# A change to a kernel

A Trainium2 kernel in raw Bass. Each change is traced through the code before it is run; then its result is given, and at the end why.

## The inputs

From the reference program:

~~~python
kernel_name = 'mk_gnn_resnorm_d2_gnn_r32_81ebd7'
~~~

The reference program's inputs, by name, type and shape:

~~~text
x: float32 [3125, 256]
src: int32 [53125]
dst: int32 [53125]
edge_attr_64: float32 [53125, 64]
edge_weight: float32 [53125]
L0_gnn_W1: float32 [256, 256]
L0_gnn_b1: float32 [256]
L0_gnn_W2: float32 [256, 256]
L0_gnn_b2: float32 [256]
L1_gnn_eps: float32 []
L1_gnn_ee_w1: float32 [64, 256]
L1_gnn_ee_b1: float32 [256]
L1_gnn_ee_w2: float32 [256, 256]
L1_gnn_ee_b2: float32 [256]
L1_gnn_w1: float32 [256, 1024]
L1_gnn_b1: float32 [1024]
L1_gnn_g1: float32 [1024]
L1_gnn_be1: float32 [1024]
L1_gnn_w2: float32 [1024, 1024]
L1_gnn_b2: float32 [1024]
L1_gnn_g2: float32 [1024]
L1_gnn_be2: float32 [1024]
L1_gnn_w3: float32 [1024, 256]
L1_gnn_b3: float32 [256]
L1_gnn_bn_g: float32 [256]
L1_gnn_bn_b: float32 [256]
~~~

## The kernel

This version passes the check below. Parts that the changes do not touch are left out, as marked.

~~~python
from contextlib import ExitStack
import concourse.bass as bass
from concourse import mybir
F32 = mybir.dt.float32
F32R = mybir.dt.float32r
I32 = mybir.dt.int32
ALU = mybir.AluOpType
ACT = mybir.ActivationFunctionType
AX_X = mybir.AxisListType.X
N, E, D, ED, H = 3125, 53125, 256, 64, 1024
P = 128
BLOCKS = -(-N // P)
TILES = E // N
# ... lines 14 to 17 left out
EDGES = [1, 4]
PAIRS = [(0, 2), (2, 2), (4, 2), (6, 2), (8, 2), (10, 2), (12, 2), (14, 2), (16, 1)]
NP = len(PAIRS)
# ... lines 21 to 23 left out
ABSENT_BLOCKS = 4
# ... lines 25 to 28 left out
AHEAD = 4
ENDING = 3
CHUNKS = [(0, 6), (6, 6), (12, 5)]
KD = D // 128
KH = H // 128
ROWS, LOW = 33, 32
LN_EPS = 1e-5
NORM_EPS = 1e-12
SLOPE = 0.2
SUMS = 10
def wait(eng, sem, value):
# ... lines 40 to 45 stand in the diff
        self.edge = edge
        self.steps = [(-1, TILES - edge, edge), (0, 0, 4)] + [(0, j, m) for j, m in PAIRS[2:]] + [(1, 0, edge)]
        self.slot = [0]
# ... lines 49 to 60 stand in the diff
        made = 0
        for group in OH_FIRST:
            first, last = OH_GROUPS[group]
            made += sum(sum_inc_at(1, n) for n in range(first, last + 1))
            if first <= c <= last:
                return made
    def fills(self, p, j):
        early = j < LAST_TILES or j >= TILES - self.edge
        return p + 1 if early else p
    def row_free(self, p, k):
        if p == 0:
# ... lines 72 to 78 stand in the diff
        if isinstance(q, int) and q == 0:
            return 0
        if k < 2:
            return SUMS * (q - 1) + 2
        if PAIRS[k][0] + PAIRS[k][1] <= TILES - self.edge:
            return SUMS * (q - 1) + k + 1
        return SUMS * q + 1
OH_SLOTS = TILES + 2 * EDGES[-1]
OH_GROUPS = [(0, 0), (1, 1), (2, 3), (4, 5), (6, 8), (9, 9)]
# ... lines 88 to 101 left out
def equal(dve, out_, lanes, which, m):
    for i in range(m):
        ins = dve.tensor_scalar(out_[:, i, :], lanes, which[:, i:i + 1], None, ALU.is_equal)
    return ins
# ... lines 106 to 110 left out
    first = 1 if isinstance(b, int) and b == 0 else 0
    last = LAST_PAIRS if is_last(b) else SUMS
    return [c for c in range(first, last)]
def exists(b):
    return not isinstance(b, int) or 0 <= b < BLOCKS
# ... lines 116 to 121 left out
def block_at(p):
    return BLOCKS - 1 if isinstance(p, int) and p == 0 else p - 1
def sum_steps_at(p):
    first = 1 if isinstance(p, int) and p == 1 else 0
    last = LAST_PAIRS if isinstance(p, int) and p == 0 else SUMS
    return [c for c in range(first, last)]
def sum_inc_at(p, c):
    if isinstance(p, int) and p == 1 and c == 1:
        return 2
    if isinstance(p, int) and p == 0 and c == LAST_PAIRS - 1:
        return SUMS - c
    return 1
def gnn_program(nc, x, xT, src, dst, weight, attrT, w1T, w2T, bias01, bias02, eps_in, ee_w1, ee_b1row, ee_b1,
# ... lines 135 to 139 left out
    with ExitStack() as keep:
# ... lines 141 to 147 left out
        rel = sb("rel", [P, BLOCKS, TILES], F32)
        lane = sb("lane", [P, ABSENT_BLOCKS * P], F32)
# ... lines 150 to 157 left out
        with ExitStack() as ca:
# ... lines 159 to 162 left out
            oh = sb("oh", [P, OH_SLOTS, P], F32R)
# ... lines 164 to 174 left out
            with ExitStack() as ci:
# ... lines 176 to 179 left out
                bad = sb("bad", [P, len(EDGES), BLOCKS, TILES], F32, ci)
# ... lines 181 to 280 left out
            def after(eng, counter, b, n):
                made, at = counter(b)
                if exists(b):
                    wait(eng, made, at + n)
# ... lines 285 to 300 left out
            def tile_cols(n, j, m=1):
                return bass.ds(n * TILES + j, m)
# ... lines 303 to 317 left out
            def counted_tile(path, n):
# ... lines 319 to 321 left out
                ahead = early_tiles(path, 0)
                n -= len(behind)
                return (0, n == 0, n == len(ahead) - 1) + ahead[n]
        with ExitStack() as cb:
            def s2(name, shape, dt):
                return sb(name, shape, dt, cb)
            def m2(name):
                return sem(name)
# ... lines 330 to 349 left out
            grow = s2("grow", [P, TILES, 2 * D], F32R)
# ... lines 351 to 370 left out
            hbx = s2("hbx", [P, D], F32)
            assert nc.sbuf_base <= stores_base
            ps_s = psum("ps_s", [P, 512], cb)
            ps_z = [psum(f"ps_z{n}", [P, 2, 512], cb) for n in range(2)]
            ps_tr = psum("ps_tr", [128, 2, 512], cb)
            ps_y = psum("ps_y", [P, 512], cb)
            consts2, norms_in = m2("consts2"), m2("norms_in")
            bias_in = [m2(f"bias_in{layer}") for layer in range(3)]
            w_high, w_copied, w_ready = m2("w_high"), m2("w_copied"), m2("w_ready")
            prep2 = m2("prep2")
            z_open = [[m2(f"z_open{n}_{half}") for half in range(2)] for n in range(2)]
            y_open = m2("y_open")
            banks_written = m2("banks_written")
            rebased = m2("rebased")
            last_high = m2("last_high")
            split_high = [m2(f"split_high{n}") for n in range(2)]
            idx2_ready = [m2(f"idx2_ready{c}") for c in range(3)]
            got = [m2(f"got{j}") for j in range(TILES)]
            hb_in, x1_in, x1_last_in = m2("hb_in"), m2("x1_in"), m2("x1_last_in")
# ... lines 390 to 395 stand in the diff
            ln = [m2(f"ln{n}") for n in range(2)]
            std = [m2(f"std{n}") for n in range(2)]
            zn_ready = [[m2(f"zn_ready{n}_{half}") for half in range(2)] for n in range(2)]
            turned2 = [m2(f"turned2_{n}") for n in range(2)]
            relu_out = [m2(f"relu_out{n}") for n in range(2)]
            a_ready = [m2(f"a_ready{n}") for n in range(2)]
            y_done = m2("y_done")
            fin = m2("fin")
            fstd = m2("fstd")
            out_stored = m2("out_stored")
# ... lines 406 to 410 left out
            LAST_SUM = SUMS - 1
# ... lines 412 to 418 left out
            LAYER_1, LAYER_2 = 2 * KD, 2 * (KD + KH)
# ... lines 420 to 423 left out
            def flat(part, half):
                if len(part.shape) == 3:
                    part = part.rearrange("p a b -> p (a b)")
# ... lines 427 to 454 left out
        def _(sp):
# ... lines 456 to 802 left out
        def _(pe):
# ... lines 804 to 818 left out
            def add_tile(bank, j, slot, start, stop):
                pe.matmul(ps_sum[bank][:, :], oh[:, slot, :], msg[:, j, 0, :], start=start, stop=False,
                          skip_group_check=True)
                return pe.matmul(ps_sum[bank][:, :], oh[:, slot, :], msg[:, j, 1, :], start=False, stop=stop,
                                 skip_group_check=True)
# ... lines 824 to 859 left out
            def products(path, b, part, tile=None):
# ... lines 861 to 891 left out
                else:
# ... lines 893 to 901 left out
                    elif k == 0:
                        pe.matmul(edge_bank(b)[:, 0:D], ones0[:, :], bias1[:, :], start=True, stop=False,
                                  skip_group_check=True)
# ... lines 905 to 954 left out
            def general_program():
                pe.wait_ge(bias0_ready, 2)
                pe.wait_ge(prep, 3)
                pe.matmul(ps_sum[0][:, 0:D], zero_oh[:, :], r0[:, :], start=True, stop=True,
                          skip_group_check=True).then_inc(summed, NP)
                def general_block(b):
                    wait(pe, s_ready, b)
                    pe.matmul(ps_sum[0][:, 0:D], zero_oh[:, :], r0[:, :], start=True, stop=False,
                              skip_group_check=True)
                    pe.matmul(ps_sum[0][:, D:2 * D], zero_oh[:, :], r0[:, :], start=False, stop=False,
                              skip_group_check=True)
# ... lines 966 to 980 left out
            def second_stage():
                def add_absent(p):
                    pe.wait_ge(counts_copied, 4)
                    for n in range(ABSENT_BLOCKS):
# ... lines 985 to 987 left out
                        if p == 1:
                            mm = pe.matmul(ps_s[:, :], counts[p][:, n * P:(n + 1) * P], row, start=False, stop=False,
                                           skip_group_check=True)
                            continue
                        for half in range(2):
                            mm = pe.matmul(ps_s[:, 0:D], counts[p][:, n * P:(n + 1) * P],
                                           row[:, half * D:(half + 1) * D], start=False,
                                           stop=n == ABSENT_BLOCKS - 1 and half == 1, skip_group_check=True)
                    mm.then_inc(absent_added, 1)
                def copy_highs(first, end):
                    for m in range(first, end):
                        piece_at, half = half_of(m)
                        pe.wait_ge(w_high, piece_at + 1)
                        wait(pe, w_ready, half_bank_free(m))
                        if m == FIRST_HALVES + 3:
                            pe.wait_ge(relu_out[0], 2)
                        pe.matmul(half_bank(m), ident_r[:, :], flat(pieces[piece_at][1], half), start=True, stop=True,
                                  skip_group_check=True).then_inc(w_copied, 1)
                def enter(made):
                    pe.wait_ge(*made)
                    pe.wait_ge(prep2, 3)
                    for bank in [ps_z[layer][:, n, :] for layer in range(2) for n in range(2)] + [ps_y[:, :]]:
                        for half in range(2):
                            mm = pe.matmul(bank[:, half * D:(half + 1) * D], zero2[:, :], lane[:, 0:D], start=half == 0,
                                           stop=half == 1, skip_group_check=True)
                    mm.then_inc(banks_written, 1)
# ... lines 1014 to 1019 stand in the diff
                        pe.wait_ge(got[j], 16)
                        for half in range(2):
                            mm = pe.matmul(ps_s[:, 0:D], oh[:, path.slot[c] + j - j0, :],
                                           grow[:, j, half * D:(half + 1) * D],
                                           start=c == 1 and j == j0 and half == 0, stop=False, skip_group_check=True)
                    if c == 1:
                        mm.then_inc(sum_done, 2)
                    elif c > 1:
                        mm.then_inc(sum_done, 1)
                    else:
# ... lines 1030 to 1045 stand in the diff
                    pe.wait_ge(h_ready, b + 1)
                    wait(pe, relu_out[0 if path.skewed else 1], 2 * b)
                    for k in range(KD):
                        mm = pe.transpose(ps_tr[:, 0, k * P:(k + 1) * P], h[:, k * 128:(k + 1) * 128], ident[:, :])
                    mm.then_inc(h_turned, 1)
                def three(acc, left, right, stop):
                    for a, b in ((0, 0), (0, 1), (1, 0)):
                        mm = pe.matmul(acc, left[a], right[b], start=False, stop=stop and a == 1,
                                       skip_group_check=True)
                    return mm
                def layer1(b, n):
# ... lines 1057 to 1059 left out
                    cols = slice(n * 512, (n + 1) * 512)
# ... lines 1061 to 1075 left out
                def layer2_with(b, n, w, first, end):
                    cols = slice(n * 512, (n + 1) * 512)
                    if w is w2_high:
                        if first == 0:
                            pe.wait_ge(z_open[1][n], b + 1)
                        for k in range(first, end):
                            if k % 4 == 0:
                                pe.wait_ge(a_ready[0], 2 * b + k // 4 + 1)
                            for a in range(2):
                                pe.matmul(ps_z[1][:, n, :], a1[:, a, k, :], w[:, k, cols], start=False, stop=False,
                                          skip_group_check=True)
# ... lines 1087 to 1092 left out
                def layer3(b, half):
# ... lines 1094 to 1096 left out
                    for k in range(half * KH // 2, (half + 1) * KH // 2):
                        mm = three(ps_y[:, 0:D], [a_of(1, b)[:, a, k, :] for a in range(2)],
                                   [w[:, k, :] for w in (w3_high, w3_low)], k == KH - 1)
                    if half == 1:
                        mm.then_inc(y_done, 1)
# ... lines 1102 to 1114 left out
                        mm = pe.transpose(ps_tr[:, half, c * P:(c + 1) * P], zn[:, k * 128:(k + 1) * 128],
                                          ident[:, :])
                    mm.then_inc(turned2[layer], 1)
# ... lines 1118 to 1124 stand in the diff
                    pe.wait_ge(prep2, 3)
                    copy_highs(0, 2)
                    for c in (1, 2, 3, 0):
# ... lines 1128 to 1133 left out
                    pe.wait_ge(w_ready, LAYER_1 - 1)
                    layer1(0, 0)
                    copy_highs(6, 7)
                    pe.wait_ge(w_ready, LAYER_1)
                    layer1(0, 1)
                    copy_highs(7, 9)
                    for c in path.ahead[0:2]:
                        near_step(path, 1, c)
                    turn_z(path, 0, 0, 0)
                    pe.wait_ge(w_ready, 6)
                    turn_z(path, 0, 0, 1)
                    copy_highs(9, 11)
                    for c in path.ahead[2:]:
# ... lines 1147 to 1156 left out
                    pe.wait_ge(w_ready, FIRST_HALVES)
# ... lines 1158 to 1163 left out
                    pe.wait_ge(w_ready, FIRST_HALVES + KH // 2)
                def late_iteration(path, i):
# ... lines 1166 to 1170 left out
                    if i == 1:
                        pe.wait_ge(w_ready, LAYER_2)
# ... lines 1173 to 1181 left out
                    if i == 1:
                        pe.wait_ge(w_ready, HALVES)
# ... lines 1184 to 1202 left out
                def last_blocks(path):
# ... lines 1204 to 1227 left out
                    mm.then_inc(y_done, 1)
# ... lines 1229 to 1236 left out
                def general_program():
                    enter((dd, DD * BLOCKS))
                    pe.wait_ge(w_ready, N_SPLIT)
                    pe.matmul(ps_s[:, 0:D], zero2[:, :], lane[:, 0:D], start=True, stop=True,
                              skip_group_check=True).then_inc(sum_done, NP)
                    def general_block(b):
                        wait(pe, h_ready, b)
# ... lines 1244 to 1247 left out
                        with pe.Fori(0, BLOCKS) as n:
                            q = b * BLOCKS + n
                            for k, (j0, m) in enumerate(PAIRS):
                                pe.wait_ge(oh2_ready, NP * q + k + 1)
# ... lines 1252 to 1279 left out
        def _(act):
# ... lines 1281 to 1325 left out
            def read_counts(chain, first, bank):
                cols = slice(first * P, (first + 2) * P)
                act.activation(counts[chain][:, cols], bank[:, D:2 * D], ACT.Copy).then_inc(counts_copied, 1)
                if chain == 1:
# ... lines 1330 to 1332 left out
                    ins.then_inc(counts_cleared, 1)
# ... lines 1334 to 1344 left out
            def target_one_hot(path, n):
                b, j = counted_tile(path, n)[3:]
                span = -1 if b == BLOCKS - 2 else 0
                act.wait_ge(source_ready, n + 1)
                act.activation(squares[:, 0:P], lane[:, (1 - span) * P:(2 - span) * P], ACT.Square,
                               bias=rel_columns[:, b * TILES + j:b * TILES + j + 1], scale=-1.0).then_inc(squared, 1)
# ... lines 1351 to 1354 left out
            def last_one_hots(path, c):
                last, n = BLOCKS - 1, c - LAST_OH
                span, j0, m = path.steps[c]
                lanes = lane[:, (1 - span) * P:(2 - span) * P]
                wait(act, last_oh, n)
                for j in range(m):
                    at = last * TILES + j0 + j
                    act.activation(sq[:, j * P:(j + 1) * P], lanes, ACT.Square, bias=rel_columns[:, at:at + 1],
                                   scale=-1.0).then_inc(last_squared, 1)
                act.wait_ge(last_squared, m * (n + 1))
                act.wait_ge(summed, SUMS * (last - 1) + c + 1)
                act.activation(oh[:, path.slot[c]:path.slot[c] + m, :].rearrange("p j n -> p (j n)"), sq[:, 0:m * P],
                               ACT.Relu, bias=ones_c[:, :], scale=-1.0).then_inc(last_oh, 1)
# ... lines 1368 to 1401 left out
            def near_program(path):
# ... lines 1403 to 1414 left out
                act.activation(ident_r[:, :], ident[:, :], ACT.Copy).then_inc(prep2, 3)
# ... lines 1416 to 1445 left out
            def second_stage():
# ... lines 1447 to 1451 left out
                def open_z(layer, b, n):
                    wait(act, zn_ready[layer][n], b)
                    source = (bias_0, bias_12)[layer]
                    act.activation(ps_z[layer][:, n, :], source[:, n * 512:(n + 1) * 512], ACT.Copy)\
                       .then_inc(z_open[layer][n], 1)
# ... lines 1457 to 1462 stand in the diff
                    act.activation(hT[:, 0, :], ps_tr[:, 0, 0:KD * P], ACT.Copy).then_inc(hT_high, 1)
                def deviation(layer, b):
                    act.wait_ge(ln[layer], LN * b + 3)
                    act.activation(mv[layer][:, 2:3], mv[layer][:, 1:2], ACT.Sqrt, bias=ln_eps[:, :])\
                       .then_inc(std[layer], 1)
                def normalize(layer, b, free=None):
# ... lines 1469 to 1475 left out
                    act.activation(zn[:, 0:512], z_of(layer, b)[:, 0, :], ACT.Identity,
                                   bias=mv[layer][:, 4:5], scale=mv[layer][:, 3:4]).then_inc(zn_ready[layer][0], 1)
                def relu_two(layer, b, half, first):
# ... lines 1479 to 1483 left out
                    for c in range(first, first + 2):
                        k = 4 * half + c
                        ins = act.activation(aF[layer][:, k, :], ps_tr[:, half, c * P:(c + 1) * P], ACT.Relu,
                                             bias=bb[:, k:k + 1], scale=gg[:, k:k + 1])
                    if first == 2:
                        ins.then_inc(relu_out[layer], 1)
# ... lines 1490 to 1496 left out
                def iteration(i):
                    if exists(i - 2):
                        finish_std(i - 2, 0)
                    if exists(i - 1):
                        open_y(i - 1)
                    if exists(i):
# ... lines 1503 to 1508 stand in the diff
                        if exists(i):
                            open_z(1, i, 0)
                        relu_two(1, i - 1, 0, 0)
# ... lines 1512 to 1525 left out
                            open_z(0, i + 1, 0)
                            open_z(0, i + 1, 1)
                def late_iteration(i):
# ... lines 1529 to 1534 stand in the diff
                    relu(1, i - 1, 0)
                    deviation(0, i)
                    normalize(0, i)
# ... lines 1538 to 1548 left out
                def last_relu():
                    def high_quarter(quarter):
                        ks = slice(2 * quarter, 2 * quarter + 2)
                        act.wait_ge(relu_out[1], 2 * LAST + quarter + 1)
                        act.activation(a2[:, 0, ks, :], aF[1][:, ks, :], ACT.Copy).then_inc(last_high, 1)
                    act.wait_ge(z_done[1], 2 * BLOCKS)
                    for k in range(KH):
                        if k % 4 == 0:
                            act.wait_ge(turned2[1], 2 * LAST + k // 4 + 1)
                        ins = act.activation(aF[1][:, k, :], ps_tr[:, k // 4, (k % 4) * P:(k % 4 + 1) * P], ACT.Relu,
                                             bias=be2[:, k:k + 1], scale=g2[:, k:k + 1])
                        if k % 2 == 1:
                            ins.then_inc(relu_out[1], 1)
# ... lines 1562 to 1591 left out
                def first_block():
                    act.wait_ge(bias_in[0], 64)
                    act.wait_ge(w_ready, 1)
                    open_z(0, 0, 0)
                    act.wait_ge(w_ready, 2)
# ... lines 1597 to 1602 left out
                    act.wait_ge(w_ready, 7)
# ... lines 1604 to 1608 left out
                    act.wait_ge(w_ready, FIRST_HALVES)
# ... lines 1610 to 1612 left out
                    act.wait_ge(w_ready, FIRST_HALVES + 5)
                    open_z(0, 1, 0)
                    act.wait_ge(w_ready, FIRST_HALVES + 6)
# ... lines 1616 to 1655 left out
        def _(dve):
            dve.memset(attr[ED:ED + 1, :], 1.0).then_inc(ones_row, 1)
            dve.memset(ones_c[:, :], 1.0).then_inc(prep, 1)
            dve.memset(ln_eps[:, :], LN_EPS).then_inc(prep, 1)
            dve.memset(zero_oh[:, :], 0.0).then_inc(prep, 1)
            dve.wait_ge(edges_in, 16)
            dve.tensor_copy(dst_f[:, :, :], dst_i[:, :, :]).then_inc(prep, 1)
            dve.wait_ge(prep, 4)
            dve.wait_ge(pool_ready, 2)
            dve.tensor_tensor(rel[:, :, :].rearrange("p b j -> p (b j)"),
                              dst_f[:, :, :].rearrange("p b j -> p (b j)"), base[:, :], ALU.subtract)\
               .then_inc(prep, 1)
# ... lines 1668 to 1681 stand in the diff
            n_prep = 5 + 2 * len(EDGES)
            dve.wait_ge(bad_total, 1)
            dve.tensor_scalar(holds[:, :], ps_d[0:1, 0:len(EDGES)], 0.0, None, ALU.is_equal).then_inc(prep, 1)
            dve.wait_ge(prep, n_prep + 1)
            dve.tensor_tensor(level[:, :], holds[:, 0:1], holds[:, 1:2], ALU.add).then_inc(level_ready, 1)
# ... lines 1687 to 1689 left out
            def constants():
                dve.wait_ge(consts, N_CONST)
                dve.tensor_scalar(r0[:, :], r0[:, :], 0.0, None, ALU.max).then_inc(prep, 1)
                dve.memset(bias0[:, :].bitcast(F32), 0.0).then_inc(prep, 1)
                dve.memset(bias1[:, :].bitcast(F32), 0.0).then_inc(prep, 1)
                dve.memset(lane_ones[:, :], 1.0).then_inc(prep, 1)
                dve.tensor_tensor(b0_all[:, :], b0_raw[:, 0, :], b0_raw[:, 1, :], ALU.add).then_inc(prep, 1)
                dve.wait_ge(prep, n_prep + 6)
                dve.tensor_copy(ones0[:, :], lane_ones[:, :]).then_inc(prep, 1)
                for row in (0, LOW):
                    dve.tensor_copy(bias0[row:row + 1, :], b0_all[row:row + 1, :]).then_inc(prep, 1)
                    dve.tensor_copy(bias1[row:row + 1, :], eb2[row:row + 1, :]).then_inc(prep, 1)
                dve.wait_ge(prep, n_prep + 11)
# ... lines 1703 to 1706 left out
                dve.tensor_scalar(eps_t[:, :], eps_raw[:, :], 2.0, None, ALU.add).then_inc(prep, 1)
                dve.wait_ge(prep, n_prep + 12)
            def near_oh(path, b, c, half=None):
                if c not in near_sum_steps(b):
                    return
                span, j0, m = path.steps[c]
                first, end = {None: (0, m), 0: (0, m // 2), 1: (m // 2, m)}[half]
                if half != 1:
                    wait(dve, summed, SUMS * (b - 1) + c + 1)
                ins = equal(dve, oh[:, path.slot[c] + first:path.slot[c] + end, :],
                            lane[:, (1 - span) * P:(2 - span) * P], rel2[:, tile_cols(b + span, j0 + first, end - first)],
                            end - first)
                if end == m:
                    ins.then_inc(oh_ready, near_inc(b, c))
            rel2 = rel[:, :, :].rearrange("p b j -> p (b j)")
# ... lines 1722 to 1731 left out
            def take_s(b, steps, bank):
                dve.wait_ge(summed, steps)
# ... lines 1734 to 1739 left out
                dve.tensor_tensor(s_r[:, D:2 * D], ps_sum[bank][:, D:2 * D], r0[:, :], ALU.add).then_inc(s_ready, 1)
            def tail(b, n, par, lag=1):
                made, at = dd_of(b)
                act_made, act_at = da_of(b)
                if n == 1:
                    dve.wait_ge(dense, b + 1)
                    dve.wait_ge(act_made, act_at + 1)
                    ins = dve.tensor_tensor(o[:, :], ps_d[:, 0:D], ol[:, :], ALU.max)
                elif n == 2:
                    dve.wait_ge(act_made, act_at + 3)
                    ins = dve.tensor_scalar(st[:, 2:3], st[:, 1:2], NORM_EPS, None, ALU.max)
                elif n == 3:
                    dve.wait_ge(made, at + 2)
                    ins = dve.reciprocal(st[:, 3:4], st[:, 2:3])
                elif n == X_READ:
                    dve.wait_ge(made, at + 3)
# ... lines 1756 to 1759 left out
                    ins = dve.scalar_tensor_tensor(y[:, :], o[:, :], st[:, 3:4], xr_at(b)[:, :], ALU.mult, ALU.add)
                elif n == 5:
                    dve.wait_ge(made, at + 4)
                    ins = dve.bn_stats(bn6[:, :], y[:, :])
                elif n == 6:
                    dve.wait_ge(made, at + 5)
                    dve.nop(nofuse=True)
                    ins = dve.bn_aggr(st[:, 3:5], bn6[:, :])
                elif n == 7:
                    dve.wait_ge(act_made, act_at + 4)
                    ins = dve.reciprocal(st[:, 6:7], st[:, 5:6])
                elif n == 8:
                    dve.wait_ge(made, at + 7)
# ... lines 1773 to 1775 left out
                    ins = dve.tensor_scalar(x1_at(b, par)[:, :], y[:, :], st[:, 3:4], st[:, 6:7], ALU.subtract,
                                            ALU.mult)
                elif n == 9:
                    dve.wait_ge(made, at + 8)
                    ins = dve.tensor_tensor(tb[:, :], x1_at(b, par)[:, :], eb2[:, :], ALU.add)
                elif n == TABLE_MADE:
                    dve.wait_ge(act_made, act_at + DA)
                    ins = dve.tensor_tensor(table_at(b, par)[:, 1, :], tb[:, :],
                                            table_at(b, par)[:, 0, :].bitcast(F32), ALU.subtract)
                else:
                    dve.wait_ge(made, at + 8)
# ... lines 1787 to 1789 left out
                    ins = dve.scalar_tensor_tensor(hb_at(b, par)[:, :], x1_at(b, par)[:, :], eps_t[:, :], edge_bank(b)[:, 0:D],
                                                   ALU.mult, ALU.add)
                ins.then_inc(made, 1)
# ... lines 1793 to 1795 left out
            def follow(q, k):
                tiles = TILES * q + PAIRS[k][0] + 2 + AHEAD
                if not isinstance(q, int) or tiles <= TILES * (BLOCKS - 1) + LAST_TILES:
                    dve.wait_ge(issued, tiles)
# ... lines 1800 to 1831 left out
            def early_sources(path):
# ... lines 1833 to 1845 left out
                dve.tensor_tensor(early_far[:, :], early_far[:, :], early_src[:, :], ALU.add).then_inc(early_ready, 1)
# ... lines 1847 to 1850 left out
            def near_program(path):
# ... lines 1852 to 1876 left out
                def first_lows(first, end):
                    for m in range(first, end):
                        piece_at, half = half_of(m)
                        whole, _, low_part = (flat(part, half) for part in pieces[piece_at])
                        dve.wait_ge(w_copied, m + 1)
                        dve.tensor_tensor(low_part, whole, half_bank(m), ALU.subtract).then_inc(w_ready, 1)
# ... lines 1883 to 1902 left out
            def general_program():
                constants()
                dve.memset(bad[0:1, 0:1, 0:1, 0:1], 0.0).then_inc(message, NP)
# ... lines 1906 to 1926 left out
            def second_stage():
# ... lines 1928 to 1930 left out
                def weight_lows(first, end):
                    for n in range(first, end):
                        whole, high_part, low_part = pieces[n]
                        dve.wait_ge(w_high, n + 1)
                        dve.tensor_tensor(low_part, whole, high_part.bitcast(F32), ALU.subtract).then_inc(w_ready, 1)
                def direct_lows(first, end):
                    for n in range(first, end):
                        whole, high_part, low_part = pieces[n]
                        dve.wait_ge(w_high, n + 1)
                        dve.tensor_tensor(low_part, whole, high_part.bitcast(F32), ALU.subtract).then_inc(w_ready, 1)
                def weight_lows_from_copies(first, end):
                    for m in range(first, end):
                        piece_at, half = half_of(m)
                        whole, _, low_part = (flat(part, half) for part in pieces[piece_at])
                        dve.wait_ge(w_copied, m + 1)
                        dve.tensor_tensor(low_part, whole, half_bank(m), ALU.subtract).then_inc(w_ready, 1)
# ... lines 1947 to 1962 stand in the diff
                    if isinstance(loaded, int) and loaded == 0:
                        dve.wait_ge(absent_added, 1)
# ... lines 1965 to 1973 stand in the diff
                       .then_inc(hT_ready, 1)
                def stats(layer, b, n):
                    dve.wait_ge(z_done[layer], 2 * b + n + 1)
# ... lines 1977 to 1998 left out
                def split(layer, b, half):
# ... lines 2000 to 2002 left out
                    if a is not (a1, a2)[layer]:
                        if layer == 0:
                            dve.wait_ge(y_done, LAST - 1)
# ... lines 2006 to 2009 left out
                    else:
                        wait(dve, y_done, b)
# ... lines 2012 to 2028 left out
                def step(b, n, ins):
                    ins.then_inc(fin, 1)
# ... lines 2031 to 2033 left out
                def finish1(b):
                    dve.wait_ge(y_done, b + 1)
# ... lines 2036 to 2045 left out
                def finish2(b, first=5, end=10):
                    if first == 5:
                        dve.wait_ge(fstd, 2 * b + 1)
                        step(b, 5, dve.reciprocal(fm[:, 6:7], fm[:, 2:3]))
                        step(b, 6, dve.scalar_tensor_tensor(v[:, :], t[:, :], fm[:, 6:7], bnb[:, :], ALU.mult,
                                                            ALU.add))
                    if end == 10:
                        step(b, 7, dve.scalar_tensor_tensor(v[:, :], v[:, :], 0.0, x1_of(b)[:, :], ALU.max, ALU.add))
# ... lines 2054 to 2061 left out
                def iteration(path, i):
                    if exists(i - 2):
                        finish1(i - 2)
                    if exists(i + 1) and exists(i):
                        for group in range(AHEAD_GROUPS, len(OH_GROUPS)):
# ... lines 2067 to 2072 stand in the diff
                        stats(1, i - 1, 0)
                    if exists(i - 2):
                        finish3(i - 2)
# ... lines 2076 to 2161 left out
                def first_block(path):
                    take_h(0, SUMS, 0)
# ... lines 2164 to 2175 left out
                    weight_lows_from_copies(11, FIRST_HALVES)
                    split(0, 0, 0)
                    split(0, 0, 1)
# ... lines 2179 to 2184 stand in the diff
                    dve.wait_ge(norms_in, 32)
                def near_program(path):
                    first_block(path)
# ... lines 2188 to 2193 left out
                def general_program():
# ... lines 2195 to 2197 left out
                    dve.tensor_scalar(dst_f[:, :, :], dst_f[:, :, :], float(ROWS_PADDED), None, ALU.add).then_inc(rebased, 1)
                    dve.wait_ge(rebased, 1)
                    def general_block(b):
                        with dve.Fori(0, BLOCKS) as n:
                            q = b * BLOCKS + n
                            for k, (j0, m) in enumerate(PAIRS):
                                dve.wait_ge(sum_done, NP * q + k + 1)
                                equal(dve, oh[:, j0:j0 + m, :], lane[:, P:2 * P], dst2[:, tile_cols(n, j0, m)], m)\
                                    .then_inc(oh2_ready, 1)
                        dve.wait_ge(oh2_ready, NP * BLOCKS * (b + 1))
# ... lines 2208 to 2214 stand in the diff
                            stats(layer, b, 1)
                            aggregate(mv[layer][:, 0:2], bs[layer][:, :, :], ln[layer], LN * b + 2)
                            norm_scalars(layer, b)
# ... lines 2218 to 2277 left out
~~~

## The check

Each version is built for the chip and then run in the instruction-level simulator with its race detector on. The run must end, and the outputs must be finite and agree with the reference within bounds. A version can fail by a data race, a semaphore race, a deadlock, NaN or inf, wrong values, a read of memory that it has not written, or a refusal by the build. The simulator fills memory that was never written with NaN and refuses most reads of bytes that still belong to an earlier tile.

## Change 1, to the kernel above

~~~diff
--- before.py
+++ after.py
@@ -40,6 +40,13 @@
     if isinstance(value, int) and value <= 0:
         return
     eng.wait_ge(sem, value)
+LANES, WINDOW = 1, 2
+WINDOWS = 2
+HALF = P // 2
+def has_window(p):
+    return not isinstance(p, int) or p >= WINDOWS
+def behind_window(p):
+    return not isinstance(p, int) or p > WINDOWS
 class Near:
     skewed = True
     def __init__(self, edge):
@@ -49,12 +56,40 @@
         for _, _, m in self.steps:
             self.slot.append(self.slot[-1] + m)
         self.ahead = [k for k in range(LAST_PAIRS, NP) if PAIRS[k][0] + PAIRS[k][1] <= TILES - edge]
+    def steps_at(self, p):
+        if not behind_window(p):
+            return sum_steps_at(p)
+        return [c for c in range(1, SUMS) if any(self.tile_kind(p, c, j) for j in self.tiles(c))]
+    def tiles(self, c):
+        _, j0, m = self.steps[c]
+        return range(j0, j0 + m)
+    def tile_kind(self, p, c, j):
+        span = self.steps[c][0]
+        if behind_window(p) and (c == 0 or span == 0 and j < self.edge):
+            return None
+        if has_window(p) and (span == 1 or span == 0 and j >= TILES - self.edge):
+            return WINDOW
+        return LANES
+    def first_and_last(self, p):
+        steps = self.steps_at(p)
+        if isinstance(p, int) and p == 1:
+            steps = self.ahead[0:1] + steps
+        plain = [(c, j) for c in steps for j in self.tiles(c) if self.tile_kind(p, c, j) == LANES]
+        return plain[0], plain[-1]
+    def first_window(self, p):
+        return [(c, j) for c in self.steps_at(p) for j in self.tiles(c) if self.tile_kind(p, c, j) == WINDOW][0]
     def sum_inc(self, p, c):
         if isinstance(p, int) and p == 1 and c in self.ahead:
             return 0
         if isinstance(p, int) and p == 1 and c == LAST_PAIRS - 1:
             return 1 + len(self.ahead)
+        if behind_window(p):
+            return c + 1 if c == self.steps_at(p)[0] else 1
         return sum_inc_at(p, c)
+    def one_hot_inc(self, p, steps):
+        if behind_window(p):
+            return steps[-1] + 1 if steps[0] == self.steps_at(p)[0] else len(steps)
+        return sum(sum_inc_at(p, c) for c in steps)
     def one_hots(self, p, c):
         if not (isinstance(p, int) and p == 1):
             return SUMS * (p - 1) + c + 1
@@ -72,7 +107,7 @@
             return 0
         if k < 2:
             return SUMS * (p - 1) + 2
-        if PAIRS[k][0] + PAIRS[k][1] <= TILES - self.edge:
+        if has_window(p - 1) or PAIRS[k][0] + PAIRS[k][1] <= TILES - self.edge:
             return 0 if p == 1 and k >= LAST_PAIRS else SUMS * (p - 1) + k + 1
         return SUMS if p == 1 else SUMS * p + 1
     def slot_free(self, q, k):
@@ -390,6 +425,8 @@
             oh2_ready = m2("oh2_ready")
             sum_done = m2("sum_done")
             h_half, h_ready = m2("h_half"), m2("h_ready")
+            h_summed, window_open, carried = m2("h_summed"), m2("window_open"), m2("carried")
+            window_lanes = m2("window_lanes")
             h_turned = m2("h_turned")
             hT_high, hT_ready = m2("hT_high"), m2("hT_ready")
             z_done = [m2(f"z_done{n}") for n in range(2)]
@@ -1014,6 +1051,11 @@
                 def add_tile(j, slot, start, stop):
                     return pe.matmul(ps_s[:, :], oh[:, slot, :], grow[:, j, :], start=start, stop=stop,
                                      skip_group_check=True)
+                def add_window_tile(j, slot):
+                    for half in range(2):
+                        mm = pe.matmul(ps_y[:, D:2 * D], oh[:, slot, :], grow[:, j, half * D:(half + 1) * D],
+                                       start=False, stop=False, skip_group_check=True)
+                    return mm
                 def first_step(path, c):
                     _, j0, m = path.steps[c]
                     for j in range(j0, j0 + m):
@@ -1030,16 +1072,21 @@
                         mm.then_inc(sum_done, SUMS - LAST_PAIRS)
                 def near_step(path, p, c):
                     span, j0, m = path.steps[c]
-                    first, last = sum_steps_at(p)[0], sum_steps_at(p)[-1]
-                    if isinstance(p, int) and p == 1:
-                        first = path.ahead[0]
-                    if c == first:
+                    first, last = path.first_and_last(p)
+                    if c == first[0]:
                         wait(pe, h_ready, p)
                     pe.wait_ge(oh2_ready, path.one_hots(p, c))
                     for j in range(j0, j0 + m):
+                        kind = path.tile_kind(p, c, j)
+                        if kind is None:
+                            continue
+                        if kind == WINDOW and (c, j) == path.first_window(p):
+                            pe.wait_ge(window_open, p - WINDOWS + 1)
                         pe.wait_ge(got[j], 16 * path.fills(p + span, j))
-                        mm = add_tile(j, path.slot[c] + j - j0, c == first and j == j0,
-                                      c == last and j == j0 + m - 1)
+                        if kind == LANES:
+                            mm = add_tile(j, path.slot[c] + j - j0, (c, j) == first, (c, j) == last)
+                        else:
+                            mm = add_window_tile(j, path.slot[c] + j - j0)
                     if path.sum_inc(p, c) > 0:
                         mm.then_inc(sum_done, path.sum_inc(p, c))
                 def turn_h(path, b):
@@ -1118,7 +1165,7 @@
                 def is_late(i):
                     return isinstance(i, int) and 0 < i <= LATE
                 def sums(path, p, first, end):
-                    for c in sum_steps_at(p):
+                    for c in path.steps_at(p):
                         if first <= c < end:
                             near_step(path, p, c)
                 def first_block(path):
@@ -1457,6 +1504,9 @@
                 def open_y(b):
                     wait(act, fin, FIN * (b - 1) + 1)
                     act.activation(ps_y[:, 0:D], bias_12[:, H:H + D], ACT.Copy).then_inc(y_open, 1)
+                def open_window(p):
+                    wait(act, carried, p - WINDOWS)
+                    act.activation(ps_y[:, D:2 * D], lane[:, 0:D], ACT.Copy, scale=0.0).then_inc(window_open, 1)
                 def h_high(b):
                     act.wait_ge(h_turned, b + 1)
                     wait(act, z_done[0], 2 * b)
@@ -1503,6 +1553,8 @@
                         h_high(i)
                     if exists(i - 2):
                         finish_std(i - 2, 1)
+                    if exists(i + 1):
+                        open_window(i + 1)
                     if exists(i - 1):
                         deviation(1, i - 1)
                         normalize(1, i - 1)
@@ -1529,6 +1581,10 @@
                     if i == 1:
                         act.wait_ge(bias_in[2], 16)
                     h_high(i)
+                    if i + 1 == WINDOWS:
+                        act.wait_ge(w_ready, LAYER_2)
+                        act.wait_ge(window_lanes, 2)
+                        open_window(WINDOWS)
                     deviation(1, i - 1)
                     normalize(1, i - 1)
                     open_z(1, i, 0)
@@ -1668,14 +1724,15 @@
             dve.wait_ge(prep, 5)
             for n, edge in enumerate(EDGES):
                 lim = TILES - edge
-                dve.tensor_scalar(bad[:, n, :, 0:edge], rel[:, :, 0:edge], float(-P), None, ALU.is_lt)
-                dve.tensor_scalar(bad[:, n, :, edge:TILES], rel[:, :, edge:TILES], 0.0, None, ALU.is_lt)\
-                   .then_inc(prep, 1)
+                parts = ((slice(0, edge), -HALF, HALF), (slice(edge, lim), 0, P), (slice(lim, TILES), HALF, P + HALF))
+                for part, low, _ in parts:
+                    ins = dve.tensor_scalar(bad[:, n, :, part], rel[:, :, part], float(low), None, ALU.is_lt)
+                ins.then_inc(prep, 1)
                 dve.wait_ge(prep, 6 + 2 * n)
-                dve.scalar_tensor_tensor(bad[:, n, :, 0:lim], rel[:, :, 0:lim], float(P), bad[:, n, :, 0:lim],
-                                         ALU.is_ge, ALU.add)
-                dve.scalar_tensor_tensor(bad[:, n, :, lim:TILES], rel[:, :, lim:TILES], float(2 * P),
-                                         bad[:, n, :, lim:TILES], ALU.is_ge, ALU.add).then_inc(prep, 1)
+                for part, _, above in parts:
+                    ins = dve.scalar_tensor_tensor(bad[:, n, :, part], rel[:, :, part], float(above),
+                                                   bad[:, n, :, part], ALU.is_ge, ALU.add)
+                ins.then_inc(prep, 1)
                 dve.wait_ge(prep, 7 + 2 * n)
             dve.reduce_sum(bad_sum[:, :], bad[:, :, :, :].rearrange("p n b j -> p n (b j)"), AX_X)\
                .then_inc(bad_ready, 1)
@@ -1947,16 +2004,30 @@
                 rel2 = rel[:, :, :].rearrange("p b j -> p (b j)")
                 dst2 = dst_f[:, :, :].rearrange("p b j -> p (b j)")
                 def near_oh(path, p, group):
-                    steps = [c for c in range(OH_GROUPS[group][0], OH_GROUPS[group][1] + 1) if c in sum_steps_at(p)]
+                    steps = [c for c in range(OH_GROUPS[group][0], OH_GROUPS[group][1] + 1) if c in path.steps_at(p)]
                     if not steps:
                         return
                     wait(dve, sum_done, SUMS * (p - 1) + steps[-1] + 1)
-                    span, j0, _ = path.steps[steps[0]]
-                    m = sum(path.steps[c][2] for c in steps)
-                    equal(dve, oh[:, path.slot[steps[0]]:path.slot[steps[0]] + m, :],
-                          lane[:, (1 - span) * P:(2 - span) * P], rel2[:, tile_cols(block_at(p) + span, j0, m)], m)\
-                        .then_inc(oh2_ready, sum(sum_inc_at(p, c) for c in steps))
-                def take_h(b, steps, loaded):
+                    for c in steps:
+                        span, j0, _ = path.steps[c]
+                        for j in path.tiles(c):
+                            kind = path.tile_kind(p, c, j)
+                            if kind is None:
+                                continue
+                            at = (1 - span) * P
+                            if kind == WINDOW:
+                                at = 0 if span == 1 else 3 * P
+                            slot = path.slot[c] + j - j0
+                            ins = equal(dve, oh[:, slot:slot + 1, :], lane[:, at:at + P],
+                                        rel2[:, tile_cols(block_at(p) + span, j, 1)], 1)
+                    ins.then_inc(oh2_ready, path.one_hot_inc(p, steps))
+                def make_window_lanes():
+                    dve.wait_ge(oh2_ready, 2 * SUMS - 1)
+                    dve.tensor_copy(lane[:, 0:HALF], lane[:, P:P + HALF]).then_inc(window_lanes, 1)
+                    dve.tensor_copy(lane[:, 3 * P:3 * P + HALF], lane[:, 2 * P:2 * P + HALF])
+                    dve.tensor_copy(lane[:, 3 * P + HALF:4 * P], lane[:, P + HALF:2 * P]).then_inc(window_lanes, 1)
+                    dve.wait_ge(window_lanes, 2)
+                def take_h(b, steps, loaded, windows=True):
                     dve.wait_ge(sum_done, steps)
                     wait(dve, hb_in, 16 * loaded)
                     wait(dve, h_turned, b)
@@ -1965,9 +2036,21 @@
                         dve.wait_ge(dd_end[-1], DD)
                         dve.tensor_tensor(h[:, :], ps_s[:, 0:D], hb_at(LAST, 0)[:, :], ALU.add).then_inc(h_ready, 1)
                         return
+                    if windows and behind_window(b):
+                        dve.wait_ge(carried, b - WINDOWS)
                     dve.tensor_tensor(h[:, :], ps_s[:, 0:D], hbx[:, :], ALU.add).then_inc(h_half, 1)
                     dve.wait_ge(h_half, loaded)
-                    dve.tensor_tensor(h[:, :], ps_s[:, D:2 * D], h[:, :], ALU.add).then_inc(h_ready, 1)
+                    if not (windows and has_window(b)):
+                        dve.tensor_tensor(h[:, :], ps_s[:, D:2 * D], h[:, :], ALU.add).then_inc(h_ready, 1)
+                        return
+                    dve.tensor_tensor(h[:, :], ps_s[:, D:2 * D], h[:, :], ALU.add).then_inc(h_summed, 1)
+                    dve.wait_ge(h_summed, b - WINDOWS + 1)
+                    dve.tensor_tensor(h[HALF:P, :], ps_y[HALF:P, D:2 * D], h[HALF:P, :], ALU.add)\
+                       .then_inc(h_ready, 1)
+                def carry(b):
+                    dve.wait_ge(hb_in, 16 * (b + 1))
+                    dve.tensor_tensor(hbx[0:HALF, :], ps_y[0:HALF, D:2 * D], hbx[0:HALF, :], ALU.add)\
+                       .then_inc(carried, 1)
                 def h_low(b):
                     dve.wait_ge(hT_high, b + 1)
                     dve.tensor_tensor(hT[:, 1, :], ps_tr[:, 0, 0:KD * P], hT[:, 0, :].bitcast(F32), ALU.subtract)\
@@ -2067,6 +2150,8 @@
                             near_oh(path, i + 1, group)
                     if exists(i):
                         h_low(i)
+                    if exists(i + 1):
+                        carry(i)
                     if exists(i - 2):
                         finish2(i - 2)
                     if exists(i - 1):
@@ -2179,6 +2264,7 @@
                     near_oh(path, 1, OH_FIRST[3])
                     near_oh(path, 1, OH_FIRST[4])
                     weight_lows_from_copies(FIRST_HALVES, FIRST_HALVES + 5)
+                    make_window_lanes()
                     take_h(1, 2 * SUMS, 1)
                     weight_lows_from_copies(FIRST_HALVES + 5, LAYER_2)
                     direct_lows(KD + KH, N_SPLIT)
@@ -2208,7 +2294,7 @@
                         dve.tensor_scalar(dst_f[:, :, :], dst_f[:, :, :], float(-P), None, ALU.add)\
                            .then_inc(rebased, 1)
                         dve.wait_ge(rebased, b + 2)
-                        take_h(b, NP * BLOCKS * (b + 1) + NP, b + 1)
+                        take_h(b, NP * BLOCKS * (b + 1) + NP, b + 1, False)
                         h_low(b)
                         for layer in range(2):
                             stats(layer, b, 0)
~~~

### Trace

1. Hunks in order.
- Module: `LANES, WINDOW`, `WINDOWS = 2`, `has_window`, `behind_window`.
- `Near`: `steps_at`, `tile_kind`, `first_and_last`, `first_window`, altered `sum_inc`, new `one_hot_inc`.
- `row_free`: the condition gains `has_window(p - 1)`.
- Semaphores: `h_summed`, `window_open`, `carried`, `window_lanes`.
- PE: `add_window_tile` into `ps_y[:, D:2 * D]`; `near_step` picks a bank per tile; `sums` uses `steps_at`.
- ACT: `open_window` zeroes `ps_y[:, D:2 * D]` from `lane`, called in `iteration` and once in `late_iteration`.
- DVE preparation: `bad` now has three column ranges with half-block limits.
- DVE second stage: `near_oh` per tile, `make_window_lanes`, longer `take_h`, new `carry`.
- `iteration` calls `carry(i)`; `first_block` calls `make_window_lanes()` before `take_h(1, 2 * SUMS, 1)`; the general path passes `False`.

2. Helpers by hand, edge 1. `steps` is (-1,16,1), (0,0,4), (0,4,2), (0,6,2), (0,8,2), (0,10,2), (0,12,2), (0,14,2), (0,16,1), (1,0,1): ten steps, c = 0..9. At p = 1 `has_window` is false, so every tile is LANES. At p = 2 steps 8 and 9 are WINDOW and step 0 remains LANES. At p = 3 step 0 is dropped and tile 0 of step 1 is None. The first step is then c = 1, so `sum_inc` returns c + 1 = 2 there and 1 for the other eight: total 10. `one_hot_inc(3, [1])` is 2, `[2, 3]` gives 2, `[6, 7, 8]` gives 3; total 10. The ten-per-p scale is kept. With edge 4, the last step-8 tile and step-7 tiles are windows, and the first remaining tile is j = 4 in step 2. Step 1 has tiles 0..3, all None, so it is not in `steps_at`; step 2 gives 3, and the total is again 10.

3. Do the new lanes name the right nodes? Column i of `lane` is used as value i - P: span 0 takes [P, 2P), span -1 takes [2P, 3P). For a late tile of the same block, rows below HALF should match P + n; the copy from `lane[:, 2 * P:2 * P + HALF]` gives that. Rows from HALF on should match n, given by `lane[:, P + HALF:2 * P]`. For span 1, rows below HALF should match n, taken from `lane[:, P:P + HALF]`, and the others keep n - P. These agree with the limits -HALF..HALF and HALF..P + HALF in `bad`. Sources and destinations do not overlap. The mapping is sound.

4. Preparation counts: per edge the first loop still ends in one `then_inc(prep, 1)` and the second in one, so `6 + 2 * n` and `7 + 2 * n` stand. The earlier instructions of each group carry no increment, but they write disjoint columns and precede the counted one on VectorE, whose queue is strict FIFO.

5. `make_window_lanes` begins with `dve.wait_ge(oh2_ready, 2 * SUMS - 1)`, which is 19. What can the count be at that point? The call stands in `first_block`, after `near_oh(path, 1, OH_FIRST[3])` and `near_oh(path, 1, OH_FIRST[4])`.
For p = 1, `one_hot_inc` returns `sum(sum_inc_at(p, c) for c in steps)`. `sum_steps_at(1)` is c = 1..9; `sum_inc_at(1, 1)` is 2, the others 1. The total is 2 + 8 = 10.

6. Does p = 0 add to `oh2_ready`? `one_hots(1, c)` starts from `made = 0` and counts only the p = 1 groups. `one_hots(2, 0)` is `SUMS * (2 - 1) + 0 + 1` = 11. So the scale puts 10 after p = 1 and leaves nothing for p = 0. The p = 0 one-hots come from the first stage, in part from `last_one_hots`, which increments `last_oh`; the printed part of `first_step` waits on `got` alone before its matmuls. If p = 0 did add ten, the PE's p = 1 and p = 2 waits would pass too soon in the version that passes. The scale of `sum_done` differs: p = 0 does count there, so `take_h(1, 2 * SUMS, 1)` rightly waits for 20. The 19 fits the `sum_done` scale, not this one.

7. Could p = 2 one-hots make up the difference earlier? Reaching 19 needs p = 2 through c = 8, nine more increments. `near_oh(path, 2, group)` first waits `sum_done >= SUMS * (p - 1) + steps[-1] + 1`, for group (6, 8) 10 + 9 = 19. That needs p = 1's steps through c = 8 summed. Five nonempty groups belong to p = 1: (1,1), (2,3), (4,5), (6,8), (9,9). Two entries of `OH_FIRST` are made on two lines shortly before the call, and only one of them can be (9,9). So at least one group with c at most 8 is made there, and PE cannot pass 19 on `sum_done` before it. Lines 2164 to 2175 are left out, but a full p = 2 sequence there would itself block. The p = 2 window tiles also need the lanes that this call makes, so they must come after it.

8. Who else could raise it? The other printed increment of `oh2_ready` is in the general path's `general_block`, a different program. VectorE is in order, so the p = 2 `near_oh` calls after the wait never issue. VectorE stays at 10 against 19. Downstream, `take_h(1, ...)` does not run, `h_ready` does not reach 2, PE stops at `h_ready`, and ACT stops at `act.wait_ge(window_lanes, 2)`.

9. Remaining places. `ps_y` is one 2 KiB bank. `carry(i)` reads `ps_y[0:HALF, D:2 * D]` on VectorE, while PE can write `ps_y[:, 0:D]` in `layer3(i - 1, ...)` once `y_open` is met. The Trainium skill's PSUM page says different engines on one bank and quadrant collide even at disjoint columns. `open_y(i - 1)` precedes `open_window(i + 1)` on ACT, so layer 3 may also be active while ACT writes the other half. Lines of PE's order that would settle this are left out; it stays a possible fault, met later than step 8.

10. `take_h` at b = 2: `h_summed >= 1` precedes the `h[HALF:P, :]` add, whose operands all start at partition 64. `carry` uses partition 0 throughout. Each instruction has one PSUM input, so operands are legal. At b = 3 `carried >= 1` is met by `carry(2)` alone if the first regular iteration is 2, as `open_window(3)` also assumes.

11. Weighing: the wait for 19 on a count of 10 stands on every schedule of the near path and comes before any window tile is opened. The shared `ps_y` bank is a possible later fault. The forecast is a hang in the first block of the second stage, with VectorE waiting on `oh2_ready`.

Verdict before the run: it deadlocks (chance of passing: 10 in 100).

### Result

The version deadlocked.

~~~text
DeadlockException: Deadlock detected!
simulate(): machine quiescent with 8 timeline(s) still parked — deadlock:
  Core 0: DVE waits for an instruction of its own.
  The program has branches, so an instruction said to be still to come may never run.
  Core 0: DVE is stuck at I-26206 (TensorCopy, kernel.py:2026): oh2_ready (Sem223) is 10 and must be >= 19. DVE I-26228 (TensorScalarPtr, kernel.py:139) would add 1, but comes 13 instructions after this wait, on the same engine; 52 more instructions would add to it.
  Core 0: PL is stuck at I-3106 (EventSemaphore, just before kernel.py:788): sum_done (Sem224) is 20 and must be >= 21. PE I-12385 (Matmult, kernel.py:1052) would add 1, but comes 29 instructions after I-12351, where PE is stuck; 83 more instructions would add to it.
  Core 0: SP is stuck at I-897 (EventSemaphore, just before kernel.py:587): h_ready (Sem226) is 1 and must be >= 2. DVE I-26215 (TensorTensor, kernel.py:2044) would add 1, but comes 6 instructions after I-26206, where DVE is stuck; 10 more instructions would add to it.
  Core 0: ACT is stuck at I-20189 (EventSemaphore, just before kernel.py:1502): w_ready (Sem188) is 17 and must be >= 18. DVE I-26217 (TensorTensor, kernel.py:2003) would add 1, but comes 7 instructions after I-26206, where DVE is stuck; 38 more instructions would add to it.
  Core 0: PE is stuck at I-12351 (EventSemaphore, just before kernel.py:1096): h_ready (Sem226) is 1 and must be >= 2. DVE I-26215 (TensorTensor, kernel.py:2044) would add 1, but comes 6 instr
~~~

## Trying a fix

Steps 5 to 8 found it: VectorE stops at the first TensorCopy of `make_window_lanes`, I-26206, with `oh2_ready` at 10 against 19. The PL, SP, ACT and PE lines wait downstream. The repair must await exactly the p = 1 one-hots, which is `SUMS`.

~~~diff
--- before.py
+++ after.py
@@ -2023,5 +2023,5 @@
                     ins.then_inc(oh2_ready, path.one_hot_inc(p, steps))
                 def make_window_lanes():
-                    dve.wait_ge(oh2_ready, 2 * SUMS - 1)
+                    dve.wait_ge(oh2_ready, SUMS)
                     dve.tensor_copy(lane[:, 0:HALF], lane[:, P:P + HALF]).then_inc(window_lanes, 1)
                     dve.tensor_copy(lane[:, 3 * P:3 * P + HALF], lane[:, 2 * P:2 * P + HALF])
~~~

The count already stands at 10, so the wait passes, and it still covers every p = 1 one-hot that read `lane` before its columns are rewritten. The p = 2 increments follow later in VectorE's order. No space or count changes. What remains is a fault the hang hid: the halves of `ps_y` shared by three engines, or `carried` in late iterations whose lines are left out. Chance of passing: 72 in 100.

The patched version failed with a data race.

~~~text
PsumBankConflict: PSUM bank conflict (core 0): DVE READ(ps_y) and the earlier PE WRITE(ps_y) both use PSUM bank 7, partitions 64-95, and nothing orders them: the earlier instruction is PE instruction #2005 and engine DVE is only synchronized with PE instructions through #1993. Two engines may not access one 2048-byte PSUM bank within the same 32-partition quadrant at the same time, reads included and whether or not their bytes overlap (here partitions 0-127 on PE and 64-127 on DVE): the bank is one single-ported RAM per partition and the hardware does not arbitrate. On trn2 the NEFF runs to completion and NRT reports TRAINIUM_NC_ERROR_TYPE_PSUM_COLLISION (NRT_EXEC_COMPLETED_WITH_ERR, code 1004), a colliding read can return corrupted data and a colliding Activation or DVE write is mostly dropped; measured for every pairing of a PE write, an Activation read or write and a DVE read or write in one block, clean across quadrants and across banks. Order the two with a semaphore wait, or put them on different banks. (neuron-cc's scheduler fences such pairs, in a pass concourse does not run;
~~~

### A second try, on top of the first

The first wait is cured and the fault it hid shows; the message's tail is cut. DVE's READ at partitions 64-127 is `ps_y[HALF:P, D:2 * D]` in `take_h`. It is ordered only through PE #1993, while PE wrote the bank at #2005, likely in `layer3`, which fills `ps_y[:, 0:D]`. `sum_done` covers the window tiles, not PE's later writes. The change set this off by putting the window in the other half of bank 7. All eight banks are taken: `ps_s` 1, `ps_z` 4, `ps_tr` 2, `ps_y` 1. A wait would hang on PE and DVE orders not printed. So plain tiles add both halves into `ps_s[:, 0:D]`, freeing `ps_s[:, D:2 * D]` for the window. The first start clears the written-bits, so no zeroing is needed. `carry`, the same slip, moves too, and PE waits for `carried` before reusing the bank.

~~~diff
--- before.py
+++ after.py
@@ -426,5 +426,5 @@
             sum_done = m2("sum_done")
             h_half, h_ready = m2("h_half"), m2("h_ready")
-            h_summed, window_open, carried = m2("h_summed"), m2("window_open"), m2("carried")
+            carried = m2("carried")
             window_lanes = m2("window_lanes")
             h_turned = m2("h_turned")
@@ -1052,8 +1052,8 @@
                     return pe.matmul(ps_s[:, :], oh[:, slot, :], grow[:, j, :], start=start, stop=stop,
                                      skip_group_check=True)
-                def add_window_tile(j, slot):
+                def add_half_tile(j, slot, at, start, stop):
                     for half in range(2):
-                        mm = pe.matmul(ps_y[:, D:2 * D], oh[:, slot, :], grow[:, j, half * D:(half + 1) * D],
-                                       start=False, stop=False, skip_group_check=True)
+                        mm = pe.matmul(ps_s[:, at:at + D], oh[:, slot, :], grow[:, j, half * D:(half + 1) * D],
+                                       start=start and half == 0, stop=stop and half == 1, skip_group_check=True)
                     return mm
                 def first_step(path, c):
@@ -1076,4 +1076,6 @@
                     if c == first[0]:
                         wait(pe, h_ready, p)
+                        if behind_window(p):
+                            pe.wait_ge(carried, p - WINDOWS)
                     pe.wait_ge(oh2_ready, path.one_hots(p, c))
                     for j in range(j0, j0 + m):
@@ -1081,11 +1083,10 @@
                         if kind is None:
                             continue
-                        if kind == WINDOW and (c, j) == path.first_window(p):
-                            pe.wait_ge(window_open, p - WINDOWS + 1)
                         pe.wait_ge(got[j], 16 * path.fills(p + span, j))
-                        if kind == LANES:
+                        if has_window(p):
+                            mm = add_half_tile(j, path.slot[c] + j - j0, D if kind == WINDOW else 0,
+                                               (c, j) == first, (c, j) == last)
+                        else:
                             mm = add_tile(j, path.slot[c] + j - j0, (c, j) == first, (c, j) == last)
-                        else:
-                            mm = add_window_tile(j, path.slot[c] + j - j0)
                     if path.sum_inc(p, c) > 0:
                         mm.then_inc(sum_done, path.sum_inc(p, c))
@@ -1505,7 +1506,4 @@
                     wait(act, fin, FIN * (b - 1) + 1)
                     act.activation(ps_y[:, 0:D], bias_12[:, H:H + D], ACT.Copy).then_inc(y_open, 1)
-                def open_window(p):
-                    wait(act, carried, p - WINDOWS)
-                    act.activation(ps_y[:, D:2 * D], lane[:, 0:D], ACT.Copy, scale=0.0).then_inc(window_open, 1)
                 def h_high(b):
                     act.wait_ge(h_turned, b + 1)
@@ -1554,6 +1552,4 @@
                     if exists(i - 2):
                         finish_std(i - 2, 1)
-                    if exists(i + 1):
-                        open_window(i + 1)
                     if exists(i - 1):
                         deviation(1, i - 1)
@@ -1582,8 +1578,4 @@
                         act.wait_ge(bias_in[2], 16)
                     h_high(i)
-                    if i + 1 == WINDOWS:
-                        act.wait_ge(w_ready, LAYER_2)
-                        act.wait_ge(window_lanes, 2)
-                        open_window(WINDOWS)
                     deviation(1, i - 1)
                     normalize(1, i - 1)
@@ -2044,11 +2036,9 @@
                         dve.tensor_tensor(h[:, :], ps_s[:, D:2 * D], h[:, :], ALU.add).then_inc(h_ready, 1)
                         return
-                    dve.tensor_tensor(h[:, :], ps_s[:, D:2 * D], h[:, :], ALU.add).then_inc(h_summed, 1)
-                    dve.wait_ge(h_summed, b - WINDOWS + 1)
-                    dve.tensor_tensor(h[HALF:P, :], ps_y[HALF:P, D:2 * D], h[HALF:P, :], ALU.add)\
+                    dve.tensor_tensor(h[HALF:P, :], ps_s[HALF:P, D:2 * D], h[HALF:P, :], ALU.add)\
                        .then_inc(h_ready, 1)
                 def carry(b):
                     dve.wait_ge(hb_in, 16 * (b + 1))
-                    dve.tensor_tensor(hbx[0:HALF, :], ps_y[0:HALF, D:2 * D], hbx[0:HALF, :], ALU.add)\
+                    dve.tensor_tensor(hbx[0:HALF, :], ps_s[0:HALF, D:2 * D], hbx[0:HALF, :], ALU.add)\
                        .then_inc(carried, 1)
                 def h_low(b):
~~~

`ps_y` no longer holds the window, so the reported pair is gone. In `ps_s`, `sum_done` orders PE's writes before the reads, and `h_ready` with `carried` orders the reads before the next start. The new risk is a hang: PE now needs `carry(p - 1)` before the first tile of p from 3 on, not only before its window. That holds if `turn_h` of that block likely comes first in the left-out order. The increments of `sum_done` stay. Chance of passing: 66 in 100.

The patched version passed the check.

The check ends clean, so on its schedules both faults are gone; the patched version was not run on a chip. In the near path after `first_block`, `ps_y` again serves layer 3 alone. Given up: a bank for the window apart from the plain sums, one full-width matmul per plain tile from p = 2, and PE's overlap with `carry`. "A wait would hang" was a guess at left-out lines and no run showed it; likewise layer 3 as the writer. The second try calls `carry` "the same slip", but no message names it: in the printed order `carry(i)` follows `finish1(i - 2)`, which waits for `y_done`, and precedes VectorE's work on block i - 1, so it looks ordered. It moved because the window did. `first_window` is left unused.

## Why change 1 failed

The deciding rule comes from the code: `sum_done` includes p = 0, `oh2_ready` does not. Before the change nothing rewrote `lane` there, so no such wait existed. Ten means that every p = 1 one-hot has finished reading the old columns, which is what the overwrite needs.

The second fault has its own rule, in the Trainium skill's PSUM page: two engines may not use one bank in the same quadrant at once, even at disjoint columns. `sum_done` covers the window tiles, not PE's later writes to the other half of the bank. Before the change, after `first_block`, the near path used only layer 3's columns of `ps_y`, which `y_open`, `y_done` and `fin` handed between the engines.

On a chip, not run, the first fault would hang: the debugging page lists unsatisfiable semaphore waits, and the PSUM page gives VectorE a strict FIFO. With that wait cured, an overlap of the second pair would raise the collision error and could corrupt the read.

The trace in hindsight. The first cause was reached; steps 5 to 7 decided it.

Step 8 is false in "ACT stops at `act.wait_ge(window_lanes, 2)`": ACT parks with `w_ready` at 17, needing 18, likely in its `first_block`. Step 2 is incomplete in "the last step-8 tile and step-7 tiles are windows": for edge 4, tile 13 in step 6 is one too.

Step 9 had the right rule and bank, and the first try's run bore its doubt out, on another pair. `carry(i)` and `open_window(i + 1)` look ordered before the work feeding layer 3 of block i - 1. The exposed read is `take_h`'s of `ps_y[HALF:P, D:2 * D]`, likely against layer 3 of block b - 2. Step 10 checked that read's partitions and inputs, but not its order against PE.

To carry over. When a new wait on a cumulative semaphore is inserted in an in-order queue, add up the increments that can arrive before that point. Do not borrow the threshold from a neighbouring semaphore whose count starts one pass earlier. When a new accumulator takes the free half of a PSUM bank, order each access to it against every other engine's use of any columns of that bank in the same 32-partition quadrants.
